# Final scale-and-add of the first four batches split across ScalarE and GpSimd, with the mixing, gate/up and tail schedules reordered

A Trainium2 kernel in raw Bass, reviewed for correctness before it was run.

## The reference

~~~python
import numpy as np
import jax
import jax.numpy as jnp
def _softmax(x, axis=-1):
    return jax.nn.softmax(x, axis=axis)
def _gelu(x):
    return jax.nn.gelu(x, approximate=True)
def _silu(x):
    return jax.nn.silu(x)
def _sigmoid(x):
    return jax.nn.sigmoid(x)
def _layernorm(x, axis=-1, eps=1e-05):
    m = jnp.mean(x, axis=axis, keepdims=True)
    v = jnp.var(x, axis=axis, keepdims=True)
    return (x - m) / jnp.sqrt(v + eps)
def _scatter_add(tgt, idx, src, axis=0):
    return tgt.at[idx].add(src)
def _segment_sum(src, seg, n):
    return jax.ops.segment_sum(src, seg, n)
kernel_name = 'mk_flamingo_gated_d1_seqx_r8_bae4a1'
def setup_inputs(seed: int=0):
    np.random.seed(seed)
    _w = jnp.asarray
    def _rec_inputs():
        import jax
        import jax.numpy as jnp
        _rk = jax.random.key(seed)
        x = 0.0003765 + 1 * jax.random.normal(jax.random.fold_in(_rk, 1), (8, 128, 256), jnp.float32)
        _lenS = 128 - jax.random.randint(jax.random.fold_in(_rk, 7), (8,), 0, max(1, 128 // 4) + 1, jnp.int32)
        _lenS2 = 128 - jax.random.randint(jax.random.fold_in(_rk, 8), (8,), 0, max(1, 128 // 4) + 1, jnp.int32)
        _ctx_2048P = jax.random.normal(jax.random.fold_in(_rk, 11), (8, 16, 256), jnp.float32)
        _ctx_2048c = jax.random.dirichlet(jax.random.fold_in(_rk, 511), 0.3 * jnp.ones((16,), jnp.float32), (8, 128))
        _ctx_2048t = jnp.einsum('bsk,bkd->bsd', _ctx_2048c, _ctx_2048P)
        _ctx_2048t = _ctx_2048t * jax.lax.rsqrt(jnp.mean(jnp.square(_ctx_2048t)) + 1e-12) * 0.953939
        ctx_2048 = -0.000292821 + 1.00034 * (_ctx_2048t + 0.3 * jax.random.normal(jax.random.fold_in(_rk, 611), (8, 128, 256), jnp.float32))
        _g = jax.random.normal(jax.random.fold_in(_rk, 9001), (2, 1), jnp.float32)
        _g = jnp.sign(_g) * jnp.maximum(jnp.abs(_g), 1.0) + (_g == 0) * 1.0
        g_xattn = _g[0]
        g_ffn = _g[1]
        return (x, ctx_2048, g_xattn, g_ffn)
    x, ctx_2048, g_xattn, g_ffn = _rec_inputs()
    def _L0_xattn_setup():
        import jax, jax.numpy as jnp
        import numpy as np
        key = jax.random.key(seed)
        k1, k2, k3, k4, k5 = jax.random.split(key, 5)
        B, D_MODEL, L = (2, 128, 256)
        HEAD_DIM = 8
        H = D_MODEL // HEAD_DIM
        return {'k': jax.random.normal(k1, (B, D_MODEL, L), dtype=jnp.float32), 'v': jax.random.normal(k2, (B, D_MODEL, L), dtype=jnp.float32), 'q': jax.random.normal(k3, (B, D_MODEL, L), dtype=jnp.float32), 'ssm_kernel': jax.random.normal(k4, (H, L), dtype=jnp.float32), 'D': jax.random.normal(k5, (H,), dtype=jnp.float32), 'head_dim': HEAD_DIM}
    _L0_xattn_all = _L0_xattn_setup()
    _L0_xattn_in = {k: v for k, v in _L0_xattn_all.items() if k in ('ssm_kernel', 'D')}
    del _L0_xattn_all
    def _L0_ffn_setup():
        import jax, jax.numpy as jnp
        import numpy as np
        EPS = 1e-05
        def _quant_weight(w):
            scale = jnp.mean(jnp.abs(w)) + EPS
            wq = jnp.clip(jnp.round(w / scale), -1.0, 1.0) * scale
            return w + jax.lax.stop_gradient(wq - w)
        def _quant_act(x):
            scale = jnp.maximum(jnp.max(jnp.abs(x), axis=-1, keepdims=True), EPS) / 127.0
            xq = jnp.clip(jnp.round(x / scale), -128.0, 127.0) * scale
            return x + jax.lax.stop_gradient(xq - x)
        def bitlinear(x, w):
            return jnp.einsum('bsi,oi->bso', _quant_act(x), _quant_weight(w))
        key = jax.random.key(seed)
        k1, k2, k3, k4 = jax.random.split(key, 4)
        d_model, d_ff = (256, 1024)
        B, S = (4, 256)
        x = jax.random.normal(k1, (B, S, d_model), dtype=jnp.float32)
        w_gate = jax.random.normal(k2, (d_ff, d_model), dtype=jnp.float32) * 0.02
        w_up = jax.random.normal(k3, (d_ff, d_model), dtype=jnp.float32) * 0.02
        w_down = jax.random.normal(k4, (d_model, d_ff), dtype=jnp.float32) * 0.02
        return {'x': x, 'w_gate': w_gate, 'w_up': w_up, 'w_down': w_down}
    _L0_ffn_all = _L0_ffn_setup()
    _L0_ffn_in = {k: v for k, v in _L0_ffn_all.items() if k in ('w_gate', 'w_up', 'w_down')}
    del _L0_ffn_all
    return {'x': x, 'ctx_2048': ctx_2048, 'g_xattn': g_xattn, 'g_ffn': g_ffn, 'L0_xattn_ssm_kernel': _L0_xattn_in['ssm_kernel'], 'L0_xattn_D': _L0_xattn_in['D'], 'L0_ffn_w_gate': _L0_ffn_in['w_gate'], 'L0_ffn_w_up': _L0_ffn_in['w_up'], 'L0_ffn_w_down': _L0_ffn_in['w_down']}
def reference(x, ctx_2048, g_xattn, g_ffn, L0_xattn_ssm_kernel, L0_xattn_D, L0_ffn_w_gate, L0_ffn_w_up, L0_ffn_w_down):
    import jax
    import jax.numpy as jnp
    def _L0_xattn_ref(k, v, q, ssm_kernel, D, head_dim):
        import jax, jax.numpy as jnp
        import numpy as np
        B, HD, L = k.shape
        H = HD // head_dim
        fft_size = 2 * L
        k_ = k.reshape(B, H, head_dim, L)
        v_ = v.reshape(B, H, head_dim, L)
        q_ = q.reshape(B, H, head_dim, L)
        kv = jnp.einsum('bhil,bhjl->bijhl', k_, v_)
        kv_f = jnp.fft.rfft(kv, n=fft_size)
        kernel_f = jnp.fft.rfft(ssm_kernel, n=fft_size)
        y = jnp.fft.irfft(kv_f * kernel_f, n=fft_size)[..., :L]
        out = y + kv * D[None, None, None, :, None]
        out = jnp.einsum('bijhl,bhil->bjhl', out, q_)
        out = jnp.transpose(out, (0, 2, 1, 3)).reshape(B, H * head_dim, L)
        return out.astype(k.dtype)
    def _L0_ffn_ref(x, w_gate, w_up, w_down):
        import jax, jax.numpy as jnp
        import numpy as np
        EPS = 1e-05
        def _quant_weight(w):
            scale = jnp.mean(jnp.abs(w)) + EPS
            wq = jnp.clip(jnp.round(w / scale), -1.0, 1.0) * scale
            return w + jax.lax.stop_gradient(wq - w)
        def _quant_act(x):
            scale = jnp.maximum(jnp.max(jnp.abs(x), axis=-1, keepdims=True), EPS) / 127.0
            xq = jnp.clip(jnp.round(x / scale), -128.0, 127.0) * scale
            return x + jax.lax.stop_gradient(xq - x)
        def bitlinear(x, w):
            return jnp.einsum('bsi,oi->bso', _quant_act(x), _quant_weight(w))
        gate = jax.nn.sigmoid(bitlinear(x, w_gate))
        up = bitlinear(x, w_up)
        h = gate * up
        return bitlinear(h, w_down)
    x = x + jnp.tanh(g_xattn[0]) * _L0_xattn_ref(ctx_2048, ctx_2048, _layernorm(x, axis=-1), L0_xattn_ssm_kernel, L0_xattn_D, 8)
    x = x + jnp.tanh(g_ffn[0]) * _L0_ffn_ref(_layernorm(x, axis=-1), L0_ffn_w_gate, L0_ffn_w_up, L0_ffn_w_down)
    return x
_drawn_inputs = setup_inputs
def setup_inputs(seed=0):
    import zlib
    import numpy as np
    out = dict(_drawn_inputs(seed))
    spreads = {}
    factors = {'L0_ffn_w_gate': 8.0, 'L0_ffn_w_up': 8.0, 'L0_ffn_w_down': 8.0}
    for name, (base, spread) in spreads.items():
        noise = np.random.default_rng([zlib.crc32(name.encode()), seed]).standard_normal(out[name].shape)
        drawn = base * np.exp(spread * noise) if base else spread * noise
        out[name] = jnp.asarray(drawn.astype(out[name].dtype))
    for name, factor in factors.items():
        out[name] = (out[name] * factor).astype(out[name].dtype)
    return out
~~~

## The kernel before

This version passed the check below.

~~~python
from contextlib import ExitStack
import concourse.bass as bass
from concourse import mybir
ALU = mybir.AluOpType
ACT = mybir.ActivationFunctionType
F32 = mybir.dt.float32
BF16 = mybir.dt.bfloat16
AX_X = mybir.AxisListType.X
LN_EPS = 1e-5
Q_EPS = 1e-5
ROUND = 12582912.0
P = 128
HD = 8
HB = HD // 2
PAIRS = 3 * HB * HB
GH = 4
def gated_block(nc, x, ctx_in, g_xattn, g_ffn, filt, D, w_gate, w_up, w_down, out):
    B, S, L = x.shape
    H = filt.shape[0]
    F = w_gate.shape[0]
    NH = 2
    BH = B // NH
    NP = B // 2
    LB = L // P
    KT = L // P
    FT = F // P
    NG = H // GH
    ROWS = LB * BH
    SLOTS = HD
    ACC = SLOTS // 4
    FW = 512
    NF = F // FW
    assert S == P and L == 2 * P and B == 8 and H * HD == P and F == 2 * FW
    with ExitStack() as ctx:
        def sb(name, shape, dt=F32):
            return ctx.enter_context(nc.sbuf_tensor(name, shape, dt))
        def ps(name, shape):
            return ctx.enter_context(nc.psum_tensor(name, shape, F32))
        def sem(name):
            return ctx.enter_context(nc.semaphore(name))
        x_sb = sb("x_sb", [P, B, L])
        ident = sb("ident", [P, P])
        flip = sb("flip", [P, P])
        identb = sb("identb", [P, P], BF16)
        skip = sb("skip", [H, 1])
        toep = sb("toep", [P, H, L])
        kT = sb("kT", [P, NH, NG, ROWS, GH, HD])
        qT = sb("qT", [P, NH, ROWS, H, HD])
        kk = sb("kk", [P, NH, NG, ROWS, GH, PAIRS])
        prod = sb("prod", [P, NH, SLOTS, ROWS, P])
        late = prod[:, 1].rearrange("p s r n -> p (s r n)")
        WN = F * L // P
        xn = late[:, WN:2 * WN].rearrange("p (b l) -> p b l", b=B)
        ctx_sb = sb("ctx_sb", [P, B, L])
        wint = [kT[:, 0].rearrange("p g r h i -> p (g r h i)").bitcast(BF16), sb("wint1", [P, WN], BF16)[:],
                sb("wint2", [P, WN], BF16)[:]]
        wgT = sb("wgT", [P, KT, F], BF16)
        wuT = sb("wuT", [P, KT, F], BF16)
        wdT = sb("wdT", [P, FT, L], BF16)
        x1 = ctx_sb
        ones = sb("ones", [P, P])
        free = kk[:, 0].rearrange("p g r h c -> p (g r h c)")
        ln2 = free[:, 0:B * L].rearrange("p (b l) -> p b l", b=B)
        xq = free[:, B * L:B * L * 3 // 2].bitcast(BF16).rearrange("p (b l) -> p b l", b=B)
        xqT = free[:, B * L * 3 // 2:2 * B * L].bitcast(BF16).rearrange("p (b k t) -> p b k t", b=B, k=KT)
        sig = sb("sig", [P, 2, FW])
        ffn = sb("ffn", [P, 2 * WN])
        hid = [ffn[:, 0:F], ffn[:, F:2 * F], free[:, 2 * B * L:2 * B * L + F], free[:, 2 * B * L + F:2 * B * L + 2 * F]]
        hq = ffn[:, 2 * F:3 * F].bitcast(BF16).rearrange("p (n f) -> p n f", n=2)
        hqT = ffn[:, 3 * F:4 * F].bitcast(BF16).rearrange("p (n f t) -> p n f t", n=2, t=P)
        wraw = [late[:, 0:WN], ffn[:, 0:WN], ffn[:, WN:2 * WN]]
        sigf = sig[:].rearrange("p n c -> p (n c)")
        filt_sb = sigf[0:H, 0:L]
        taps = sigf[0:H, L:2 * L + P]
        junk = sigf.bitcast(BF16)
        y_sb = x_sb
        gains = sb("gains", [P, 2])
        tg = sb("tg", [P, 2])
        warm = sb("warm", [P, 1])
        stats = sb("stats", [P, B, 6])
        mv = sb("mv", [P, B, 2])
        rstd = sb("rstd", [P, B])
        veps = sb("veps", [P, B])
        neghalf = sb("neghalf", [P, B])
        stats2 = sb("stats2", [P, B, 6])
        mv2 = sb("mv2", [P, B, 2])
        rstd2 = sb("rstd2", [P, B])
        veps2 = sb("veps2", [P, B])
        negmean = sb("negmean", [P, BH])
        wabs = sb("wabs", [P, 3])
        wscale = sb("wscale", [P, 3])
        winv = sb("winv", [P, 3])
        dscale = sb("dscale", [P, 1])
        roundc = sb("roundc", [P, 1])
        unround = sb("unround", [P, 1])
        amax = sb("amax", [P, B])
        xs = sb("xs", [P, B])
        xinv = sb("xinv", [P, B])
        xrec = sb("xrec", [P, B])
        gs = sb("gs", [P, B])
        us = sb("us", [P, B])
        hm = sb("hm", [P, B])
        hs = sb("hs", [P, B])
        xam = sb("xam", [P, B])
        hrec = sb("hrec", [P, B])
        hinv = sb("hinv", [P, B])
        os_ = sb("os_", [P, B])
        taps_dram = nc.dram_tensor("taps_dram", (H, P + L), F32, kind="Internal").ap()
        conv = ps("conv", [P, 3, 512])
        gate = ps("gate", [P, 512])
        up = ps("up", [P, 2, 512])
        tr = ps("tr", [P, 512])
        acc = ps("acc", [P, 512])
        early = [gate[:], up[:, 0, :], up[:, 1, :], acc[:]]
        turned = [b.bitcast(BF16) for b in early[0:3]]
        s_ctx = [sem(f"ctx_loaded{i}") for i in range(NH)]
        s_x = [sem(f"x_loaded{i}") for i in range(NH)]
        s_taps = sem("taps_loaded")
        s_skip = sem("skip_loaded")
        s_tapsz = sem("taps_cleared")
        s_tapsd = sem("taps_added")
        s_tapsw = sem("taps_written")
        s_toep = [sem(f"toep_loaded{i}") for i in range(NG)]
        s_g = sem("gains_loaded")
        s_w = [sem(f"w_loaded{i}") for i in range(3)]
        s_const = sem("constants_set")
        s_ident = sem("ident_set")
        s_tg = sem("tanh_done")
        s_st = sem("ln1_stats")
        s_mv = sem("ln1_meanvar")
        s_rs = sem("ln1_rstd")
        s_vp = sem("ln1_veps")
        s_xn = sem("ln1_done")
        s_early = sem("early_transposed")
        s_earlyc = sem("early_copied")
        s_kk0 = sem("first_pairs_formed")
        s_kk = sem("pairs_formed")
        s_conv = sem("head_convolved")
        s_prod = sem("head_products")
        s_add1 = sem("addends_halved_once")
        s_add = sem("addends_halved")
        s_wabs = sem("w_abs_summed")
        s_wsum = sem("w_abs_total")
        s_wsc = sem("w_scales")
        s_dsc = sem("down_scale")
        s_wround = sem("w_rounded")
        s_wT = sem("w_turned")
        s_wTc = sem("w_turned_copied")
        s_wint = sem("w_integers")
        s_mix = sem("pair_mixed")
        s_x1 = sem("residual_done")
        s_mv2 = sem("ln2_meanvar")
        s_ln2 = sem("x_scale_chain")
        s_gs = sem("gate_scale_done")
        s_nm = sem("negated_mean")
        s_center = sem("x1_centred")
        s_xinv = sem("x_inverse_scale")
        s_lnr = sem("x_rounded")
        s_vp2 = sem("ln2_veps")
        s_rs2 = sem("ln2_rstd")
        s_xq = sem("x_quantised")
        s_xqp = sem("xq_transposed")
        s_xqT = sem("xq_copied")
        s_gate = sem("gate_done")
        s_up = sem("up_done")
        s_sig = sem("sigmoid_done")
        s_hid = sem("hidden_done")
        s_hch = sem("hidden_scale_chain")
        s_os = sem("out_scale_done")
        s_hr = sem("hidden_rounded")
        s_hq = sem("hidden_quantised")
        s_hp = sem("hidden_transposed")
        s_hT = sem("hidden_copied")
        s_y = sem("ffn_done")
        s_fin = sem("final_done")
        s_out = sem("out_stored")
        block = ctx.enter_context(nc.Block())
        WSUM_AT = {0: 6, 1: 9, 2: 14}
        TURN_W_AT = {0: -1, 1: 1, 2: 5}
        DVE_PAIRS = {(0, 0): 1, (0, 2): 2, (1, 0): 3}
        POOL_PAIRS = {(0, 1): 1, (0, 3): 2, (1, 1): 3, (1, 2): 4, (1, 3): 5}
        MIX_AT = 3
        XQ_AT = 12
        GU_AT = {0: 13, 1: 15}
        @block.sync
        def _(sp):
            def load_half(dst, src, s, done):
                sp.dma_start(dst[:, s * BH:(s + 1) * BH, :],
                             src[s * BH:(s + 1) * BH].rearrange("b p l -> p b l")).then_inc(done, 16)
            sp.dma_start(filt_sb, filt).then_inc(s_taps, 16)
            load_half(ctx_sb, ctx_in, 0, s_ctx[0])
            load_half(x_sb, x, 0, s_x[0])
            sp.wait_ge(s_tapsd, 2)
            sp.dma_start(taps_dram, taps).then_inc(s_tapsw, 16)
            load_half(ctx_sb, ctx_in, 1, s_ctx[1])
            sp.wait_ge(s_tapsw, 16)
            def load_toep(g):
                sp.dma_start(toep[:, g * GH:(g + 1) * GH], bass.AP(
                    taps_dram.tensor, g * GH * (P + L), [[1, P], [P + L, GH], [1, L]])).then_inc(s_toep[g], 16)
            def load_weight(i, w):
                sp.dma_start(wraw[i].rearrange("p (t d) -> p t d", d=w.shape[1]),
                             w.rearrange("(t p) d -> p t d", p=P)).then_inc(s_w[i], 16)
            load_toep(0)
            load_half(x_sb, x, 1, s_x[1])
            load_toep(1)
            load_weight(0, w_gate)
            load_toep(2)
            load_weight(1, w_up)
            load_toep(3)
            load_weight(2, w_down)
            for t in range(B):
                sp.wait_ge(s_fin, t + 1)
                sp.dma_start(out[t], y_sb[:, t, :]).then_inc(s_out, 16)
            sp.wait_ge(s_out, 16 * B)
        def hidden_bank(t):
            return (tr[:] if t < BH or t % 2 == 0 else conv[:, 0, :]).bitcast(BF16)
        def xq_bank(n):
            return (tr[:], conv[:, 2, :], tr[:])[n].bitcast(BF16)
        def out_bank(t):
            return (acc[:] if t < BH or t % 2 == 0 else conv[:, 1, :])[:, 0:L]
        def gate_bank(n):
            return gate[:] if n < NF * BH or n % 2 == 0 else conv[:, 2, :]
        def mix_bank(p):
            return (acc[:], tr[:], conv[:, 0, :], conv[:, 1, :])[p]
        def form_pairs(eng, s, g):
            kg = kT[:, s, g].rearrange("p r h i -> p (r h) i")
            og = kk[:, s, g].rearrange("p r h c -> p (r h) c")
            n = ROWS * GH
            for blk, i0, j0 in ((0, 0, 0), (1, HB, HB), (2, 0, HB)):
                o = og[:, :, blk * HB * HB:(blk + 1) * HB * HB].rearrange("p n (i j) -> p n i j", i=HB)
                a = kg[:, :, i0:i0 + HB].unsqueeze(3).to_broadcast([P, n, HB, HB])
                b = kg[:, :, j0:j0 + HB].unsqueeze(2).to_broadcast([P, n, HB, HB])
                last = eng.tensor_tensor(o, a, b, ALU.mult)
            return last
        @block.gpsimd
        def _(pool):
            pool.dma_start(skip[:], D.unsqueeze(1)).then_inc(s_skip, 16)
            nc.gpsimd.memset(ident[:], 0.0).then_inc(s_const, 1)
            nc.gpsimd.memset(identb[:], 0.0).then_inc(s_const, 1)
            nc.gpsimd.memset(flip[:], 0.0).then_inc(s_const, 1)
            pool.wait_ge(s_const, 3)
            nc.gpsimd.affine_select(out=ident[:], in_=ident[:], compare_op=ALU.not_equal, fill=1.0,
                                    base=0, pattern=[[-1, P]], channel_multiplier=1).then_inc(s_ident, 1)
            nc.gpsimd.affine_select(out=identb[:], in_=identb[:], compare_op=ALU.not_equal, fill=1.0,
                                    base=0, pattern=[[-1, P]], channel_multiplier=1).then_inc(s_ident, 1)
            nc.gpsimd.affine_select(out=flip[:], in_=flip[:], compare_op=ALU.not_equal, fill=1.0,
                                    base=1 - P, pattern=[[1, P]], channel_multiplier=1).then_inc(s_ident, 1)
            pool.dma_start(gains[:, 0:1], g_xattn.unsqueeze(0).to_broadcast([P, 1])).then_inc(s_g, 16)
            pool.dma_start(gains[:, 1:2], g_ffn.unsqueeze(0).to_broadcast([P, 1])).then_inc(s_g, 16)
            nc.gpsimd.memset(neghalf[:], -0.5).then_inc(s_const, 1)
            nc.gpsimd.memset(ones[:], 1.0).then_inc(s_const, 1)
            pool.wait_ge(s_const, 5)
            def rstd_of_half(s):
                pool.wait_ge(s_vp, s + 1)
                half = slice(s * BH, (s + 1) * BH)
                nc.gpsimd.tensor_tensor(rstd[:, half], veps[:, half], neghalf[:, half], ALU.pow).then_inc(s_rs, 1)
            def pairs(s, g):
                form_pairs(nc.gpsimd, s, g).then_inc(s_kk, 1)
            halved = [0]
            def halve(s, h0, n=GH):
                pool.wait_ge(s_prod, s * H + h0 + n)
                c = slice(h0 * HD, (h0 + n) * HD)
                lo = prod[:, s, 0:4, :, c].rearrange("p s r (h a j) -> p (s r) h a j", a=2, j=HB)
                hi = prod[:, s, 4:8, :, c].rearrange("p s r (h a j) -> p (s r) h a j", a=2, j=HB)
                for a in range(2):
                    nc.gpsimd.tensor_tensor(lo[:, :, :, a], lo[:, :, :, a], hi[:, :, :, 1 - a], ALU.add).then_inc(s_add1, 1)
                halved[0] += 1
                pool.wait_ge(s_add1, 2 * halved[0])
                nc.gpsimd.tensor_tensor(prod[:, s, 0:2, :, c], prod[:, s, 0:2, :, c], prod[:, s, 2:4, :, c],
                                        ALU.add).then_inc(s_add, 1)
            def rstd_of(n, b0, nb):
                pool.wait_ge(s_vp2, n + 1)
                nc.gpsimd.tensor_tensor(rstd2[:, b0:b0 + nb], veps2[:, b0:b0 + nb], neghalf[:, 0:nb],
                                        ALU.pow).then_inc(s_rs2, 1)
            def integers(t):
                pool.wait_ge(s_hr, t + 1)
                if t >= 2:
                    pool.wait_ge(s_hp, t - 1)
                nc.gpsimd.tensor_scalar(hq[:, t % 2, :], hid[t % 4], -ROUND, 1.0, ALU.add,
                                        ALU.mult).then_inc(s_hq, 1)
            rstd_of_half(0)
            pool.wait_ge(s_earlyc, 2)
            pairs(0, 1)
            pairs(0, 3)
            rstd_of_half(1)
            halve(0, 0)
            pairs(1, 1)
            halve(0, 4)
            halve(0, 8)
            halve(0, 12, 2)
            halve(0, 14, 2)
            pairs(1, 2)
            rstd_of(0, 0, 4)
            pairs(1, 3)
            halve(1, 0)
            halve(1, 4)
            halve(1, 8)
            halve(1, 12, 2)
            halve(1, 14, 2)
            integers(0)
            integers(1)
            rstd_of(1, 4, 2)
            rstd_of(2, 6, 2)
            for t in range(2, B):
                integers(t)
        @block.scalar
        def _(act):
            def copy_k(n, s, lb):
                act.wait_ge(s_early, n + 1)
                nc.scalar.copy(kT[:, s, :, lb * BH:(lb + 1) * BH].rearrange("p g b h i -> p b g (h i)"),
                               early[n % 4].rearrange("p (b g c) -> p b g c", b=BH, g=NG)).then_inc(s_earlyc, 1)
            def copy_q(n, s, lb):
                act.wait_ge(s_early, n + 1)
                nc.scalar.copy(qT[:, s, lb * BH:(lb + 1) * BH].rearrange("p b h i -> p (b h i)"),
                               early[n % 4]).then_inc(s_earlyc, 1)
            def sum_abs(i):
                act.wait_ge(s_w[i], 16)
                if i:
                    act.wait_ge(s_wabs, i)
                else:
                    act.wait_ge(s_tapsw, 16)
                nc.scalar.activation(junk, wraw[i], ACT.Abs, accum_out=wabs[:, i:i + 1]).then_inc(s_wabs, 1)
            def round_weight(i):
                act.wait_ge(s_wsc, 2 * (i + 1))
                nc.scalar.activation(wraw[i], wraw[i], ACT.Identity, bias=roundc[:],
                                     scale=winv[:, i:i + 1]).then_inc(s_wround, 1)
            def sign_weight(i):
                act.wait_ge(s_wround, i + 1)
                if i == 0:
                    act.wait_ge(s_kk, NG // 2)
                    act.wait_ge(s_kk0, NG // 2)
                nc.scalar.activation(wint[i], wraw[i], ACT.Sign, bias=unround[:]).then_inc(s_wint, 1)
            def copy_weight(i):
                for c in range(2):
                    n = 2 * i + c
                    act.wait_ge(s_wT, n + 1)
                    dst = (wgT, wuT)[i][:, c, :] if i < 2 else \
                        wdT[:, c * 4:(c + 1) * 4, :].rearrange("p f o -> p (f o)")
                    nc.scalar.copy(dst, turned[n % 3]).then_inc(s_wTc, 1)
            act.wait_ge(s_tapsz, 3)
            nc.scalar.activation(warm[:], roundc[:], ACT.Sigmoid)
            for lb in range(LB):
                copy_k(lb, 0, lb)
            for lb in range(LB):
                copy_k(2 + lb, 1, lb)
            act.wait_ge(s_g, 32)
            nc.scalar.activation(tg[:], gains[:], ACT.Tanh).then_inc(s_tg, 1)
            act.wait_ge(s_tapsz, 3)
            for lb in range(LB):
                copy_q(4 + lb, 0, lb)
            sum_abs(0)
            for lb in range(LB):
                copy_q(6 + lb, 1, lb)
            sum_abs(1)
            round_weight(0)
            sign_weight(0)
            sum_abs(2)
            round_weight(1)
            sign_weight(1)
            copy_weight(0)
            round_weight(2)
            sign_weight(2)
            copy_weight(1)
            copy_weight(2)
            act.wait_ge(s_nm, 1)
            for b in range(BH):
                nc.scalar.activation(ln2[:, b], x1[:, b], ACT.Identity, bias=negmean[:, b:b + 1]).then_inc(s_center, 1)
            act.wait_ge(s_xinv, 1)
            for b in range(BH):
                nc.scalar.activation(ln2[:, b], ln2[:, b], ACT.Identity, bias=roundc[:],
                                     scale=xinv[:, b:b + 1]).then_inc(s_lnr, 1)
            act.wait_ge(s_lnr, BH)
            nc.scalar.activation(xq[:, 0:BH].rearrange("p b l -> p (b l)"), ln2[:, 0:BH].rearrange("p b l -> p (b l)"),
                                 ACT.Identity, bias=unround[:]).then_inc(s_xq, 1)
            def copy_xq(n, b0, nb):
                act.wait_ge(s_xqp, n + 1)
                nc.scalar.copy(xqT[:, b0:b0 + nb].rearrange("p b k t -> p (b k t)"), xq_bank(n)[:, 0:nb * L]).then_inc(s_xqT, 1)
            def sigmoid(t):
                for f in range(NF):
                    n = NF * t + f
                    act.wait_ge(s_gate, n + 1)
                    if n >= 2:
                        act.wait_ge(s_hid, n - 1)
                    nc.scalar.activation(sig[:, n % 2, :], gate_bank(n), ACT.Sigmoid,
                                         scale=gs[:, t:t + 1]).then_inc(s_sig, 1)
            def round_hidden(t):
                act.wait_ge(s_hch, 4 * (t + 1))
                nc.scalar.activation(hid[t % 4], hid[t % 4], ACT.Identity, bias=roundc[:],
                                     scale=hinv[:, t:t + 1]).then_inc(s_hr, 1)
            def copy_hidden(t):
                act.wait_ge(s_hp, t + 1)
                if t >= 2:
                    act.wait_ge(s_y, t - 1)
                nc.scalar.copy(hqT[:, t % 2].rearrange("p f t -> p (f t)"), hidden_bank(t)).then_inc(s_hT, 1)
            act.wait_ge(s_wabs, 3)
            act.wait_ge(s_gs, 1)
            copy_xq(0, 0, 4)
            sigmoid(0)
            sigmoid(1)
            round_hidden(0)
            copy_hidden(0)
            sigmoid(2)
            round_hidden(1)
            copy_hidden(1)
            sigmoid(3)
            round_hidden(2)
            round_hidden(3)
            copy_hidden(2)
            copy_xq(1, 4, 2)
            act.wait_ge(s_gs, 2)
            copy_hidden(3)
            sigmoid(4)
            copy_xq(2, 6, 2)
            sigmoid(5)
            round_hidden(4)
            act.wait_ge(s_gs, 3)
            sigmoid(6)
            copy_hidden(4)
            round_hidden(5)
            sigmoid(7)
            copy_hidden(5)
            round_hidden(6)
            copy_hidden(6)
            round_hidden(7)
            copy_hidden(7)
        @block.vector
        def _(dve):
            nc.vector.memset(taps, 0.0).then_inc(s_tapsz, 1)
            nc.vector.memset(roundc[:], ROUND).then_inc(s_tapsz, 1)
            nc.vector.memset(unround[:], -ROUND).then_inc(s_tapsz, 1)
            dve.wait_ge(s_taps, 16)
            dve.wait_ge(s_skip, 16)
            dve.wait_ge(s_tapsz, 3)
            nc.vector.tensor_copy(taps[:, 0:L], filt_sb[:, ::-1]).then_inc(s_tapsd, 1)
            dve.wait_ge(s_tapsd, 1)
            nc.vector.tensor_tensor(taps[:, L - 1:L], taps[:, L - 1:L], skip[:], ALU.add).then_inc(s_tapsd, 1)
            def ln_stats(s):
                half = slice(s * BH, (s + 1) * BH)
                dve.wait_ge(s_x[s], 16)
                for b in range(s * BH, (s + 1) * BH):
                    nc.vector.bn_stats(stats[:, b], x_sb[:, b]).then_inc(s_st, 1)
                dve.wait_ge(s_st, (s + 1) * BH)
                for b in range(s * BH, (s + 1) * BH):
                    nc.vector.bn_aggr(mv[:, b], stats[:, b]).then_inc(s_mv, 1)
                dve.wait_ge(s_mv, (s + 1) * BH)
                nc.vector.tensor_scalar(veps[:, half], mv[:, half, 1], LN_EPS, None, ALU.add).then_inc(s_vp, 1)
            def ln_apply(s):
                dve.wait_ge(s_rs, s + 1)
                for b in range(s * BH, (s + 1) * BH):
                    nc.vector.tensor_scalar(xn[:, b].rearrange("p (a l) -> p a l", a=LB)[:, :, ::-1],
                                            x_sb[:, b].rearrange("p (a l) -> p a l", a=LB), mv[:, b, 0:1],
                                            rstd[:, b:b + 1], ALU.subtract, ALU.mult).then_inc(s_xn, 1)
            ln_stats(0)
            dve.wait_ge(s_earlyc, 2)
            form_pairs(nc.vector, 0, 0).then_inc(s_kk0, 1)
            ln_apply(0)
            form_pairs(nc.vector, 0, 2).then_inc(s_kk0, 1)
            ln_stats(1)
            def products(s, h):
                n = s * H + h
                dve.wait_ge(s_conv, n + 1)
                z = conv[:, n % 3, 0:ROWS * PAIRS].rearrange("p (r c) -> p r c", r=ROWS)
                zac = z[:, :, 0:2 * HB * HB].rearrange("p r (i j) -> p r i j", i=HD)
                zb = z[:, :, 2 * HB * HB:PAIRS].rearrange("p r (i j) -> p r i j", i=HB)
                q = qT[:, s, :, h]
                pr = prod[:, s, :, :, h * HD:(h + 1) * HD].rearrange("p s r j -> p r s j")
                nc.vector.tensor_tensor(pr[:, :, :, 0:HB], q.unsqueeze(3).to_broadcast([P, ROWS, HD, HB]),
                                        zac, ALU.mult)
                nc.vector.tensor_tensor(pr[:, :, 0:HB, HB:HD], q[:, :, 0:HB].unsqueeze(3).to_broadcast([P, ROWS, HB, HB]),
                                        zb, ALU.mult)
                nc.vector.tensor_tensor(pr[:, :, HB:HD, HB:HD], q[:, :, HB:HD].unsqueeze(3).to_broadcast([P, ROWS, HB, HB]),
                                        zb.rearrange("p r i j -> p r j i"), ALU.mult).then_inc(s_prod, 1)
            def weight_scale(i):
                dve.wait_ge(s_wsum, i + 1)
                c = slice(i, i + 1)
                nc.vector.tensor_scalar(wscale[:, c], tr[:, c], 1.0 / (F * L), Q_EPS, ALU.mult, ALU.add).then_inc(s_wsc, 1)
                dve.wait_ge(s_wsc, 2 * i + 1)
                nc.vector.reciprocal(winv[:, c], wscale[:, c]).then_inc(s_wsc, 1)
            dve.wait_ge(s_earlyc, 6)
            for h in range(H):
                if h == 3:
                    ln_apply(1)
                if h == 9:
                    form_pairs(nc.vector, 1, 0).then_inc(s_kk0, 1)
                for i in range(3):
                    if h == WSUM_AT[i] + 1:
                        weight_scale(i)
                products(0, h)
            dve.wait_ge(s_tg, 1)
            nc.vector.tensor_tensor(dscale[:], wscale[:, 2:3], tg[:, 1:2], ALU.mult).then_inc(s_dsc, 1)
            dve.wait_ge(s_wint, 1)
            def residual(p):
                dve.wait_ge(s_mix, p + 1)
                two = slice(2 * p, 2 * p + 2)
                nc.vector.scalar_tensor_tensor(
                    out=x1[:, two].rearrange("p b l -> p (b l)"), in0=mix_bank(p), scalar=tg[:, 0:1],
                    in1=x_sb[:, two].rearrange("p b l -> p (b l)"), op0=ALU.mult, op1=ALU.add).then_inc(s_x1, 1)
                dve.wait_ge(s_x1, p + 1)
                for b in (2 * p, 2 * p + 1):
                    nc.vector.bn_stats(stats2[:, b], x1[:, b]).then_inc(s_mv2, 1)
            def mean_var(b0, nb):
                dve.wait_ge(s_mv2, 2 * b0 + nb)
                for b in range(b0, b0 + nb):
                    nc.vector.bn_aggr(mv2[:, b], stats2[:, b]).then_inc(s_mv2, 1)
                dve.wait_ge(s_mv2, 2 * (b0 + nb))
                nc.vector.tensor_scalar(veps2[:, b0:b0 + nb], mv2[:, b0:b0 + nb, 1], LN_EPS, None, ALU.add).then_inc(s_vp2, 1)
            ln2_steps = [0]
            def quantise_first():
                bs = slice(0, BH)
                def step(ins):
                    ins.then_inc(s_ln2, 1)
                    ln2_steps[0] += 1
                    dve.wait_ge(s_ln2, ln2_steps[0])
                dve.wait_ge(s_center, BH)
                step(nc.vector.tensor_reduce(amax[:, bs], ln2[:, bs], AX_X, ALU.max, apply_absolute_value=True))
                dve.wait_ge(s_rs2, 1)
                step(nc.vector.tensor_tensor(xam[:, bs], amax[:, bs], rstd2[:, bs], ALU.mult))
                step(nc.vector.tensor_scalar(xs[:, bs], xam[:, bs], Q_EPS, 1.0 / 127, ALU.max, ALU.mult))
                step(nc.vector.reciprocal(xrec[:, bs], xs[:, bs]))
                nc.vector.tensor_tensor(xinv[:, bs], xrec[:, bs], rstd2[:, bs], ALU.mult).then_inc(s_xinv, 1)
                nc.vector.tensor_scalar(gs[:, bs], xs[:, bs], wscale[:, 0:1], None, ALU.mult).then_inc(s_gs, 1)
                step(nc.vector.tensor_scalar(us[:, bs], xs[:, bs], wscale[:, 1:2], None, ALU.mult))
            def quantise_x(n, b0, nb):
                bs = slice(b0, b0 + nb)
                def step(ins, wait=True):
                    ins.then_inc(s_ln2, 1)
                    ln2_steps[0] += 1
                    if wait:
                        dve.wait_ge(s_ln2, ln2_steps[0])
                for b in range(b0, b0 + nb):
                    step(nc.vector.tensor_scalar(ln2[:, b], x1[:, b], mv2[:, b, 0:1], None, ALU.subtract), b == b0 + nb - 1)
                step(nc.vector.tensor_reduce(amax[:, bs], ln2[:, bs], AX_X, ALU.max, apply_absolute_value=True))
                dve.wait_ge(s_rs2, n + 1)
                step(nc.vector.tensor_tensor(xam[:, bs], amax[:, bs], rstd2[:, bs], ALU.mult))
                step(nc.vector.tensor_scalar(xs[:, bs], xam[:, bs], Q_EPS, 1.0 / 127, ALU.max, ALU.mult))
                step(nc.vector.reciprocal(xrec[:, bs], xs[:, bs]))
                step(nc.vector.tensor_tensor(xinv[:, bs], xrec[:, bs], rstd2[:, bs], ALU.mult))
                for b in range(b0, b0 + nb):
                    step(nc.vector.tensor_scalar(ln2[:, b], ln2[:, b], xinv[:, b:b + 1], ROUND, ALU.mult, ALU.add),
                         b == b0 + nb - 1)
                nc.vector.tensor_scalar(xq[:, bs].rearrange("p b l -> p (b l)"), ln2[:, bs].rearrange("p b l -> p (b l)"),
                                        -ROUND, None, ALU.add).then_inc(s_xq, 1)
                nc.vector.tensor_scalar(gs[:, bs], xs[:, bs], wscale[:, 0:1], None, ALU.mult).then_inc(s_gs, 1)
                step(nc.vector.tensor_scalar(us[:, bs], xs[:, bs], wscale[:, 1:2], None, ALU.mult), False)
            def hidden(t):
                for f in range(NF):
                    n = NF * t + f
                    dve.wait_ge(s_sig, n + 1)
                    dve.wait_ge(s_up, n + 1)
                    if t >= 4:
                        dve.wait_ge(s_hq, t - 3)
                    elif n == 0:
                        dve.wait_ge(s_wint, 3)
                    nc.vector.tensor_tensor(hid[t % 4][:, f * FW:(f + 1) * FW], up[:, n % 2, :],
                                            sig[:, n % 2, :], ALU.mult).then_inc(s_hid, 1)
                dve.wait_ge(s_hid, NF * (t + 1))
                c = slice(t, t + 1)
                def step(k, ins):
                    ins.then_inc(s_hch, 1)
                    dve.wait_ge(s_hch, 4 * t + k)
                dve.wait_ge(s_ln2, us_ready[t])
                step(1, nc.vector.tensor_reduce(hm[:, c], hid[t % 4], AX_X, ALU.max, apply_absolute_value=True))
                step(2, nc.vector.tensor_scalar(hs[:, c], hm[:, c], us[:, c], Q_EPS, ALU.mult, ALU.max))
                step(3, nc.vector.reciprocal(hrec[:, c], hs[:, c]))
                nc.vector.tensor_scalar(hinv[:, c], hrec[:, c], us[:, c], 127.0, ALU.mult, ALU.mult).then_inc(s_hch, 1)
                nc.vector.tensor_scalar(os_[:, c], hs[:, c], dscale[:], 1.0 / 127, ALU.mult, ALU.mult).then_inc(s_os, 1)
            def final(t):
                dve.wait_ge(s_y, t + 1)
                dve.wait_ge(s_os, t + 1)
                nc.vector.scalar_tensor_tensor(
                    out=y_sb[:, t], in0=out_bank(t), scalar=os_[:, t:t + 1],
                    in1=x1[:, t], op0=ALU.mult, op1=ALU.add).then_inc(s_fin, 1)
            us_ready = {}
            for k in range(H):
                products(1, k)
                if k == MIX_AT:
                    residual(0)
                if k == MIX_AT + 1:
                    residual(1)
                    mean_var(0, 4)
                    nc.vector.tensor_scalar(negmean[:], mv2[:, 0:BH, 0], -1.0, None, ALU.mult).then_inc(s_nm, 1)
                if k == MIX_AT + 3:
                    quantise_first()
                    us_ready |= {t: ln2_steps[0] for t in range(4)}
            hidden(0)
            hidden(1)
            residual(2)
            mean_var(4, 2)
            residual(3)
            mean_var(6, 2)
            hidden(2)
            final(0)
            quantise_x(1, 4, 2)
            us_ready |= {t: ln2_steps[0] for t in (4, 5)}
            hidden(3)
            final(1)
            quantise_x(2, 6, 2)
            final(2)
            us_ready |= {t: ln2_steps[0] for t in (6, 7)}
            hidden(4)
            final(3)
            hidden(5)
            hidden(6)
            final(4)
            hidden(7)
            final(5)
            final(6)
            final(7)
        @block.tensor
        def _(pe):
            def turn_input(n, src, b0, lb):
                if n >= 4:
                    pe.wait_ge(s_earlyc, n - 3)
                for i in range(BH):
                    block_in = src[:, b0 + i, lb * P:(lb + 1) * P]
                    last = nc.tensor.transpose(early[n % 4][:, i * P:(i + 1) * P], block_in, ident[:])
                last.then_inc(s_early, 1)
            pe.wait_ge(s_ident, 3)
            pe.wait_ge(s_ctx[0], 16)
            for lb in range(LB):
                turn_input(lb, ctx_sb, 0, lb)
            pe.wait_ge(s_ctx[1], 16)
            for lb in range(LB):
                turn_input(2 + lb, ctx_sb, BH, lb)
            def convolve(s, h):
                n = s * H + h
                if h % GH == 0:
                    g = h // GH
                    if s == 0:
                        pe.wait_ge(s_toep[g], 16)
                    if (s, g) in DVE_PAIRS:
                        pe.wait_ge(s_kk0, DVE_PAIRS[s, g])
                    else:
                        pe.wait_ge(s_kk, POOL_PAIRS[s, g])
                if n >= 3:
                    pe.wait_ge(s_prod, n - 2)
                z = conv[:, n % 3, 0:ROWS * PAIRS]
                pairs = kk[:, s, h // GH, :, h % GH, :]
                half = BH * PAIRS
                nc.tensor.matmul(z[:, half:2 * half], toep[:, h, 0:P], pairs[:, 0:BH], start=True, stop=False,
                                 skip_group_check=True)
                nc.tensor.matmul(z, toep[:, h, P:L], pairs, start=False, stop=True,
                                 skip_group_check=True).then_inc(s_conv, 1)
            def sum_weight(i):
                pe.wait_ge(s_wabs, i + 1)
                pe.wait_ge(s_const, 5)
                if i:
                    pe.wait_ge(s_wsc, 2 * i - 1)
                nc.tensor.matmul(tr[:, i:i + 1], ones[:], wabs[:, i:i + 1], start=True, stop=True).then_inc(s_wsum, 1)
            def turn_weight(i):
                pe.wait_ge(s_wint, i + 1)
                for c in range(2):
                    n = 2 * i + c
                    if n >= 3:
                        pe.wait_ge(s_wTc, n - 2)
                    for q in range(8):
                        if i < 2:
                            src = wint[i][:, q * L + c * P:q * L + (c + 1) * P]
                        else:
                            f, o = c * 4 + q // 2, q % 2
                            src = wint[i][:, o * F + f * P:o * F + (f + 1) * P]
                        last = nc.tensor.transpose(turned[n % 3][:, q * P:(q + 1) * P], src, identb[:])
                    last.then_inc(s_wT, 1)
            pe.wait_ge(s_xn, BH)
            for lb in range(LB):
                turn_input(4 + lb, xn, 0, lb)
            for h in range(H):
                convolve(0, h)
                if h == 5:
                    pe.wait_ge(s_xn, 2 * BH)
                    for lb in range(LB):
                        turn_input(6 + lb, xn, BH, lb)
                for i in range(3):
                    if h == WSUM_AT[i]:
                        sum_weight(i)
            pe.wait_ge(s_earlyc, 8)
            turn_weight(0)
            def mix(p):
                s = p // 2
                pe.wait_ge(s_add, (NG + 1) * (s + 1))
                dst = mix_bank(p)
                for i in range(2):
                    for lb in range(LB):
                        c = (i * LB + lb) * P
                        for a in range(ACC):
                            last = nc.tensor.matmul(dst[:, c:c + P], prod[:, s, a, lb * BH + 2 * (p % 2) + i, :], flip[:],
                                                    start=(a == 0), stop=(a == ACC - 1))
                last.then_inc(s_mix, 1)
            def turn_xq(n, b0, nb):
                pe.wait_ge(s_xq, n + 1)
                if n == 2:
                    pe.wait_ge(s_hT, BH)
                for b in range(nb):
                    for k in range(KT):
                        c = (b * KT + k) * P
                        last = nc.tensor.transpose(xq_bank(n)[:, c:c + P], xq[:, b0 + b, k * P:(k + 1) * P], identb[:])
                last.then_inc(s_xqp, 1)
            def gate_up(t):
                if t in (0, 4, 6):
                    pe.wait_ge(s_xqT, {0: 1, 4: 2, 6: 3}[t])
                if t == 0:
                    pe.wait_ge(s_wTc, 6)
                for f in range(NF):
                    n = NF * t + f
                    if n:
                        pe.wait_ge(s_sig, n if n <= NF * BH else n - 1)
                    for k in range(KT):
                        last = nc.tensor.matmul(gate_bank(n), xqT[:, t, k, :], wgT[:, k, f * FW:(f + 1) * FW],
                                                start=(k == 0), stop=(k == KT - 1))
                    last.then_inc(s_gate, 1)
                    if n >= 2:
                        pe.wait_ge(s_hid, n - 1)
                    for k in range(KT):
                        last = nc.tensor.matmul(up[:, n % 2, :], xqT[:, t, k, :], wuT[:, k, f * FW:(f + 1) * FW],
                                                start=(k == 0), stop=(k == KT - 1))
                    last.then_inc(s_up, 1)
            def turn_hidden(t):
                pe.wait_ge(s_hq, t + 1)
                for f in range(FT):
                    last = nc.tensor.transpose(hidden_bank(t)[:, f * P:(f + 1) * P], hq[:, t % 2, f * P:(f + 1) * P], identb[:])
                last.then_inc(s_hp, 1)
            def down(t):
                pe.wait_ge(s_hT, t + 1)
                if 0 < t <= BH:
                    pe.wait_ge(s_fin, t)
                elif t > BH + 1:
                    pe.wait_ge(s_fin, t - 1)
                elif t == 0:
                    pe.wait_ge(s_x1, 2)
                for f in range(FT):
                    last = nc.tensor.matmul(out_bank(t), hqT[:, t % 2, f, :], wdT[:, f, :],
                                            start=(f == 0), stop=(f == FT - 1))
                last.then_inc(s_y, 1)
            for k in range(H):
                convolve(1, k)
                for i in range(3):
                    if k == TURN_W_AT[i]:
                        turn_weight(i)
                if k == MIX_AT:
                    mix(0)
                    mix(1)
                if k == XQ_AT:
                    turn_xq(0, 0, 4)
                for t in range(BH):
                    if k == GU_AT.get(t):
                        gate_up(t)
            pe.wait_ge(s_prod, 2 * H)
            mix(2)
            mix(3)
            turn_hidden(0)
            gate_up(2)
            down(0)
            pe.wait_ge(s_hT, 1)
            turn_hidden(1)
            gate_up(3)
            down(1)
            pe.wait_ge(s_hT, 2)
            turn_hidden(2)
            down(2)
            pe.wait_ge(s_hT, 3)
            turn_hidden(3)
            turn_xq(1, 4, 2)
            gate_up(4)
            down(3)
            turn_xq(2, 6, 2)
            gate_up(5)
            pe.wait_ge(s_xqT, 3)
            gate_up(6)
            turn_hidden(4)
            down(4)
            gate_up(7)
            pe.wait_ge(s_x1, 4)
            turn_hidden(5)
            down(5)
            pe.wait_ge(s_hT, 5)
            turn_hidden(6)
            down(6)
            pe.wait_ge(s_hT, 6)
            turn_hidden(7)
            down(7)
_INS = ['x', 'ctx_2048', 'g_xattn', 'g_ffn', 'L0_xattn_ssm_kernel', 'L0_xattn_D', 'L0_ffn_w_gate', 'L0_ffn_w_up',
        'L0_ffn_w_down']
def kernel(**inputs):
    import numpy as np
    import concourse.bacc as bacc
    from concourse.bass_utils import run_bass_kernel_spmd
    nc = bacc.Bacc("TRN2", target_bir_lowering=False, num_devices=1)
    arrays, args = {}, []
    for name in _INS:
        a = np.ascontiguousarray(inputs[name])
        arrays[name] = a
        args.append(nc.dram_tensor(name, a.shape, mybir.dt.from_np(a.dtype), kind="ExternalInput").ap())
    x = inputs['x']
    args.append(nc.dram_tensor("out", x.shape, F32, kind="ExternalOutput").ap())
    gated_block(nc, *args)
    r = run_bass_kernel_spmd(nc, [arrays], core_ids=[0])
    return r.results[0]["out"]
~~~

## The change

The change takes the output step of batches 0 to 3 off VectorE. ScalarE scales the down-projection out of PSUM into `y_sb`, and GpSimd then adds the residual `x1`, so VectorE can go straight on to quantising and the hidden products. `mix(0)` is issued one head earlier and the first mixes one at a time, and the gate/up matmuls of batch 0 are spread over two convolution heads. The pair products, integer conversions, transposes and copies are reordered so each engine meets its inputs sooner.

~~~diff
--- before.py
+++ after.py
@@ -171,18 +171,20 @@
         s_hq = sem("hidden_quantised")
         s_hp = sem("hidden_transposed")
         s_hT = sem("hidden_copied")
         s_y = sem("ffn_done")
+        s_scaled = sem("out_scaled")
+        s_fin1 = sem("first_finals_done")
         s_fin = sem("final_done")
         s_out = sem("out_stored")
         block = ctx.enter_context(nc.Block())
         WSUM_AT = {0: 6, 1: 9, 2: 14}
         TURN_W_AT = {0: -1, 1: 1, 2: 5}
         DVE_PAIRS = {(0, 0): 1, (0, 2): 2, (1, 0): 3}
         POOL_PAIRS = {(0, 1): 1, (0, 3): 2, (1, 1): 3, (1, 2): 4, (1, 3): 5}
-        MIX_AT = 3
+        MIX_AT = 2
         XQ_AT = 12
-        GU_AT = {0: 13, 1: 15}
+        GU_AT = {14: (0, 0), 15: (0, 1)}
         @block.sync
         def _(sp):
             def load_half(dst, src, s, done):
                 sp.dma_start(dst[:, s * BH:(s + 1) * BH, :],
@@ -208,9 +210,12 @@
             load_weight(1, w_up)
             load_toep(3)
             load_weight(2, w_down)
             for t in range(B):
-                sp.wait_ge(s_fin, t + 1)
+                if t < BH:
+                    sp.wait_ge(s_fin1, t + 1)
+                else:
+                    sp.wait_ge(s_fin, t + 1 - BH)
                 sp.dma_start(out[t], y_sb[:, t, :]).then_inc(s_out, 16)
             sp.wait_ge(s_out, 16 * B)
         def hidden_bank(t):
             return (tr[:] if t < BH or t % 2 == 0 else conv[:, 0, :]).bitcast(BF16)
@@ -277,32 +282,43 @@
                 if t >= 2:
                     pool.wait_ge(s_hp, t - 1)
                 nc.gpsimd.tensor_scalar(hq[:, t % 2, :], hid[t % 4], -ROUND, 1.0, ALU.add,
                                         ALU.mult).then_inc(s_hq, 1)
+            def add_residual(t):
+                pool.wait_ge(s_scaled, t + 1)
+                nc.gpsimd.tensor_tensor(y_sb[:, t], y_sb[:, t], x1[:, t], ALU.add).then_inc(s_fin1, 1)
             rstd_of_half(0)
             pool.wait_ge(s_earlyc, 2)
             pairs(0, 1)
             pairs(0, 3)
             rstd_of_half(1)
+            pool.wait_ge(s_earlyc, 4)
+            pairs(1, 1)
             halve(0, 0)
-            pairs(1, 1)
             halve(0, 4)
             halve(0, 8)
             halve(0, 12, 2)
             halve(0, 14, 2)
             pairs(1, 2)
+            pairs(1, 3)
             rstd_of(0, 0, 4)
-            pairs(1, 3)
             halve(1, 0)
             halve(1, 4)
             halve(1, 8)
             halve(1, 12, 2)
             halve(1, 14, 2)
             integers(0)
-            integers(1)
             rstd_of(1, 4, 2)
             rstd_of(2, 6, 2)
-            for t in range(2, B):
+            integers(1)
+            integers(2)
+            add_residual(0)
+            add_residual(1)
+            integers(3)
+            add_residual(2)
+            integers(4)
+            add_residual(3)
+            for t in range(5, B):
                 integers(t)
         @block.scalar
         def _(act):
             def copy_k(n, s, lb):
@@ -391,8 +407,13 @@
                 act.wait_ge(s_hp, t + 1)
                 if t >= 2:
                     act.wait_ge(s_y, t - 1)
                 nc.scalar.copy(hqT[:, t % 2].rearrange("p f t -> p (f t)"), hidden_bank(t)).then_inc(s_hT, 1)
+            def scale_out(t):
+                act.wait_ge(s_y, t + 1)
+                act.wait_ge(s_os, t + 1)
+                act.wait_ge(s_x1, t // 2 + 1)
+                nc.scalar.activation(y_sb[:, t], out_bank(t), ACT.Identity, scale=os_[:, t:t + 1]).then_inc(s_scaled, 1)
             act.wait_ge(s_wabs, 3)
             act.wait_ge(s_gs, 1)
             copy_xq(0, 0, 4)
             sigmoid(0)
@@ -401,19 +422,23 @@
             copy_hidden(0)
             sigmoid(2)
             round_hidden(1)
             copy_hidden(1)
+            scale_out(0)
             sigmoid(3)
             round_hidden(2)
+            copy_xq(1, 4, 2)
+            scale_out(1)
+            copy_hidden(2)
             round_hidden(3)
-            copy_hidden(2)
-            copy_xq(1, 4, 2)
             act.wait_ge(s_gs, 2)
+            sigmoid(4)
             copy_hidden(3)
-            sigmoid(4)
-            copy_xq(2, 6, 2)
+            scale_out(2)
             sigmoid(5)
             round_hidden(4)
+            scale_out(3)
+            copy_xq(2, 6, 2)
             act.wait_ge(s_gs, 3)
             sigmoid(6)
             copy_hidden(4)
             round_hidden(5)
@@ -578,9 +603,9 @@
                 if k == MIX_AT + 1:
                     residual(1)
                     mean_var(0, 4)
                     nc.vector.tensor_scalar(negmean[:], mv2[:, 0:BH, 0], -1.0, None, ALU.mult).then_inc(s_nm, 1)
-                if k == MIX_AT + 3:
+                if k == MIX_AT + 4:
                     quantise_first()
                     us_ready |= {t: ln2_steps[0] for t in range(4)}
             hidden(0)
             hidden(1)
@@ -588,18 +613,14 @@
             mean_var(4, 2)
             residual(3)
             mean_var(6, 2)
             hidden(2)
-            final(0)
             quantise_x(1, 4, 2)
             us_ready |= {t: ln2_steps[0] for t in (4, 5)}
             hidden(3)
-            final(1)
             quantise_x(2, 6, 2)
-            final(2)
             us_ready |= {t: ln2_steps[0] for t in (6, 7)}
             hidden(4)
-            final(3)
             hidden(5)
             hidden(6)
             final(4)
             hidden(7)
@@ -694,14 +715,14 @@
                     for k in range(KT):
                         c = (b * KT + k) * P
                         last = nc.tensor.transpose(xq_bank(n)[:, c:c + P], xq[:, b0 + b, k * P:(k + 1) * P], identb[:])
                 last.then_inc(s_xqp, 1)
-            def gate_up(t):
+            def gate_up(t, fs=range(NF)):
                 if t in (0, 4, 6):
                     pe.wait_ge(s_xqT, {0: 1, 4: 2, 6: 3}[t])
                 if t == 0:
                     pe.wait_ge(s_wTc, 6)
-                for f in range(NF):
+                for f in fs:
                     n = NF * t + f
                     if n:
                         pe.wait_ge(s_sig, n if n <= NF * BH else n - 1)
                     for k in range(KT):
@@ -721,11 +742,11 @@
                 last.then_inc(s_hp, 1)
             def down(t):
                 pe.wait_ge(s_hT, t + 1)
                 if 0 < t <= BH:
-                    pe.wait_ge(s_fin, t)
+                    pe.wait_ge(s_scaled, t)
                 elif t > BH + 1:
-                    pe.wait_ge(s_fin, t - 1)
+                    pe.wait_ge(s_fin, t - 1 - BH)
                 elif t == 0:
                     pe.wait_ge(s_x1, 2)
                 for f in range(FT):
                     last = nc.tensor.matmul(out_bank(t), hqT[:, t % 2, f, :], wdT[:, f, :],
@@ -737,14 +758,16 @@
                     if k == TURN_W_AT[i]:
                         turn_weight(i)
                 if k == MIX_AT:
                     mix(0)
+                if k == MIX_AT + 1:
                     mix(1)
                 if k == XQ_AT:
                     turn_xq(0, 0, 4)
-                for t in range(BH):
-                    if k == GU_AT.get(t):
-                        gate_up(t)
+                if k in GU_AT:
+                    t, f = GU_AT[k]
+                    gate_up(t, [f])
+            gate_up(1)
             pe.wait_ge(s_prod, 2 * H)
             mix(2)
             mix(3)
             turn_hidden(0)
@@ -753,18 +776,18 @@
             pe.wait_ge(s_hT, 1)
             turn_hidden(1)
             gate_up(3)
             down(1)
+            turn_xq(1, 4, 2)
             pe.wait_ge(s_hT, 2)
             turn_hidden(2)
+            gate_up(4)
             down(2)
             pe.wait_ge(s_hT, 3)
             turn_hidden(3)
-            turn_xq(1, 4, 2)
-            gate_up(4)
+            gate_up(5)
             down(3)
             turn_xq(2, 6, 2)
-            gate_up(5)
             pe.wait_ge(s_xqT, 3)
             gate_up(6)
             turn_hidden(4)
             down(4)
~~~

## The check

The check is the build for the chip, then a run in the instruction-level simulator with its race detector on. The run must end, and the outputs must be finite and agree with the reference within bounds. The ways it can end:

A. it passes
B. a data race: two accesses to the same memory (SBUF, PSUM or DRAM) that nothing orders, a PSUM bank conflict among them
C. a semaphore race: a wait that different increments can meet, or an increment or clear that is not ordered with a wait and can change what the wait sees
D. deadlock or hang: instructions wait on each other for ever, whether the build finds the cycle, the simulator stops, or the run times out
E. NaN or inf turns up in an output or on the way
F. wrong values: finite, but they differ from the reference by more than the check allows
G. a read of memory that was never written or still holds another tile's data, or an access out of bounds
H. the build refuses the kernel: no space, an operand or instruction that the hardware rules do not allow, or a check of the builder such as low-precision accumulation
I. the chip stops the program with an error

## The review, before the run

**`y_sb`/`x_sb` (riskiest: a new writer on aliased memory).** `scale_out(t)` writes `x_sb[:, t]`, which `residual(t//2)` reads on VectorE. `act.wait_ge(s_x1, t // 2 + 1)` orders that. The earlier `bn_stats` and `ln_apply` reads precede it on the same in-order queue. `residual(2)` and `residual(3)` read only batches 4 to 7, which `scale_out` never writes.

`add_residual(t)` waits `s_scaled >= t+1`. It reads `x1` with no wait on `s_x1`, but the order carries through ScalarE's wait. The stores use `s_fin1` 1..4, then `s_fin` 1..4. Only Pool increments the first and only VectorE the second.

**`acc` bank.** `down(0)` waits `s_x1` 2, after `residual(0)` has read `mix(0)`. `down(1..4)` wait `s_scaled` 1..4, so each follows the ScalarE read of the previous batch. `down(6)` waits `s_fin` 6-1-4=1, which is `final(4)`. `down(7)` waits 2, which is `final(5)` and the right event for `conv[:, 1]`. `down(5)` needs only `s_x1` 4, waited before `turn_hidden(5)`.

**`tr` bank.**
- `mix(1)` follows `weight_scale(2)`, because `s_add` 5 needs `s_prod` 16.
- `turn_xq(0)` follows `residual(1)` through `s_nm`, the centring and `s_xq`.
- `turn_hidden(0)` follows `copy_xq(0)` through the `s_xqT` 1 wait in `gate_up(0)`.
- `turn_hidden(1..3)` wait `s_hT` 1..3, `turn_xq(2)` waits `s_hT` 4, and `turn_hidden(4)` comes after `s_xqT` 3.

**`conv[:, 2]`.** `turn_xq(1)` now runs before `turn_hidden(2)`, still after `s_prod` 32. The next writer is gate n=9 in `gate_up(4)`, which waits `s_xqT` 2.

**Split `gate_up`.** f=0 at k=14 waits `s_xqT` 1 and `s_wTc` 6. f=1 at k=15 waits `s_sig` 1, which `sigmoid(0)` gives after gate 1. `gate_up(1)` needs `s_hid` 1, which comes after `products(1, 15)`. `convolve(1, 15)` is already issued by then, so there is no cycle.

**Pool order.** `pairs(1,1)` moved ahead of `halve(0,0)`, losing its indirect protection. The new `pool.wait_ge(s_earlyc, 4)` covers both `copy_k` writes of half 1. The order of `s_kk` still matches `POOL_PAIRS` 1..5. `rstd_of(0)` after `pairs(1,3)` still gives `s_rs2` 1, and those pairs wait on nothing later.

**Deadlock trace of the tail.**
- `scale_out(0)` needs `s_y` 1. `down(0)` needs `s_hT` 1 and is queued before `turn_hidden(1)` on PE.
- `integers(1)` now sits behind `rstd_of(2)`. That needs `residual(3)`, whose `mix(3)` needs only `s_add` 10 and comes before `turn_hidden(0)` on PE.
- `copy_xq(1)` needs `turn_xq(1)`, behind `down(1)`, which needs `s_scaled` 1, already given. `scale_out(1)` then has `s_y` 2.
- `integers(3)` sits behind `add_residual(1)`, with `s_scaled` 2 given before `round_hidden(3)`.
- `copy_hidden(3)` needs `turn_hidden(3)`, behind `down(2)`, with `s_hT` 3 and `s_scaled` 2 both earlier on ScalarE.
- `scale_out(3)` precedes `copy_xq(2)`. `down(3)` precedes `turn_xq(2)` and needs `s_hT` 4 and `s_scaled` 3, both available.
- `integers(4)` needs `s_scaled` 3 and `s_hr` 5. `down(4)` needs `s_scaled` 4. From there the order is the old one.

**Other buffers.** `hq` keeps its `s_hp` t-1 wait, `hqT` its `s_y` t-1, `hid` its `s_hq` t-3, and `sig` its `s_hid` n-1. `us_ready` is set before `hidden(4)` is built.

**Aliases.** `ln2` in `kk[:, 0]` is first written after `s_nm`, which follows every `convolve(0, h)`.

**Legality and numerics.** Pool touches SBUF only and ScalarE reads PSUM, as the Trainium skill's "PSUM — Partial Sum Buffer" page requires. The default bias with a pointer scale was already used by the Sigmoid calls.

The least trusted place is the ScalarE/Pool/PE ring around `s_scaled`, `s_hq` and `s_hT`; the trace closes it.

A 91%, B 3%, C 1%, D 3%, E 0.3%, F 1%, G 0.3%, H 0.3%, I 0.1%.

Forecast: A

## The result

The version passed the check.

## An earlier try

An earlier version of this change deadlocked:

~~~text
DeadlockException: Deadlock detected!
simulate(): machine quiescent with 32 timeline(s) still parked — deadlock:
  core 0 I-1172: parked on DeviceAcquire { device: Engine { engine: PE, component: WAIT_STAGE }, role: OTHER, parts: DeviceParts { mask: 65535, mode: 0 } }
  core 0 I-1172: parked on SemWait { wait: SyncWait { sync_type: semaphore, id: 166, ant_name: Some("out_scaled"), wait_mode: sem_ge_imm, wait_value: Some(1), wait_reg: None }, receive_overhead_ns: 29 }
  core 0 I-1173: parked on DeviceAcquire { device: Engine { engine: PE, component: WAIT_STAGE }, role: OTHER, parts: DeviceParts { mask: 65535, mode: 0 } }
  core 0 I-1174: parked on DeviceAcquire { device: Engine { engine: PE, component: WAIT_STAGE }, role: OTHER, parts: DeviceParts { mask: 65535, mode: 0 } }
  core 0 I-1175: parked on DeviceAcquire { device: Engine { engine: PE, component: WAIT_STAGE }, role: OTHER, parts: DeviceParts { mask: 65535, mode: 0 } }
  core 0 I-1176: parked on DeviceAcquire { device: Engine { engine: PE, component: WAIT_STAGE }, role: OTHER, parts: DeviceParts { mask: 65535, mode: 0 } }
[cut]
~~~

From that version to this one:

~~~diff
--- before.py
+++ after.py
@@ -423,14 +423,14 @@
             sigmoid(2)
             round_hidden(1)
             copy_hidden(1)
+            scale_out(0)
             sigmoid(3)
             round_hidden(2)
             copy_xq(1, 4, 2)
-            scale_out(0)
+            scale_out(1)
             copy_hidden(2)
             round_hidden(3)
             act.wait_ge(s_gs, 2)
-            scale_out(1)
             sigmoid(4)
             copy_hidden(3)
             scale_out(2)
@@ -604,7 +604,7 @@
                     residual(1)
                     mean_var(0, 4)
                     nc.vector.tensor_scalar(negmean[:], mv2[:, 0:BH, 0], -1.0, None, ALU.mult).then_inc(s_nm, 1)
-                if k == MIX_AT + 3:
+                if k == MIX_AT + 4:
                     quantise_first()
                     us_ready |= {t: ln2_steps[0] for t in range(4)}
             hidden(0)
@@ -759,6 +759,7 @@
                         turn_weight(i)
                 if k == MIX_AT:
                     mix(0)
+                if k == MIX_AT + 1:
                     mix(1)
                 if k == XQ_AT:
                     turn_xq(0, 0, 4)
~~~

## Which parts matter

Each of these was run through the same check:

- the change without its part at lines 301 to 416 (from `integers(1)`) of the kernel before: deadlocked ("DeadlockException: Deadlock detected! / simulate(): machine quiescent with 29 timeline(s) still parked — deadlock: /   core 0 I-1148: parked on DeviceAcquire { device: Engine { engine: PE, component: WAIT_STAGE }, role: OTHER, parts: DeviceParts { mask: 65535, mode: 0 } }")

## Why

**The ScalarE/PE ring around `s_scaled`.** A wrong order here stops the kernel, as the earlier try shows.

- In that version ScalarE's order was `copy_xq(1, 4, 2)`, then `scale_out(0)`. PE's order was `down(1)`, then `turn_xq(1, 4, 2)`.
- `down(1)` waits on `pe.wait_ge(s_scaled, t)` with t=1. Only `scale_out(0)` can supply that increment, and it stood behind `copy_xq(1, 4, 2)`.
- `copy_xq(1, 4, 2)` waits for `s_xqp` 2, which `turn_xq(1, 4, 2)` gives. That stood behind `down(1)`, so the ring closed.
- The log agrees: instruction I-1172 is parked on PE, on `out_scaled` with `wait_value: Some(1)`.

The version that passed puts `scale_out(0)` straight after `copy_hidden(1)`. By then `s_y` 1 has been given, because `copy_hidden(1)` needs `turn_hidden(1)`, which follows `down(0)` on PE. `s_os` 1 comes from `hidden(0)` on VectorE, which waits on nothing later in this ring. So `down(1)` is freed before ScalarE reaches `copy_xq(1, 4, 2)`.

The same rule holds further on. `scale_out(1)` follows `copy_xq(1, 4, 2)` and frees `down(2)`. `scale_out(2)` frees `down(3)`. `scale_out(3)` stands before `copy_xq(2, 6, 2)`, whose `turn_xq(2, 6, 2)` follows `down(3)`. By the code, `down(3)` waits for `s_hT` 4 and `s_scaled` 3, neither of which `scale_out(3)` gives, so swapping `scale_out(3)` with `copy_xq(2, 6, 2)` would close no such ring. That swap was not run.

**The run with a part left out.** Lines 301 to 416 of the old kernel span the Pool tail, the definition of `scale_out` and the ScalarE order. Without them nothing increments `s_scaled` or `s_fin1`, while `down(1)` and the stores still wait for them. That run deadlocked. Its printed line names no semaphore, so that PE parked at `down(1)` is read from the code. The run shows that this part is needed as a whole; that the missing increments stopped it is read from the code, and the run says nothing about their finer order.

**The `acc` bank.** `down(1)` to `down(4)` wait for `s_scaled` 1 to 4, so each starts after ScalarE has read the previous batch. From t=6 the wait becomes `pe.wait_ge(s_fin, t - 1 - BH)`: `down(6)` waits for 1, `final(4)`, and `down(7)` for 2, `final(5)`. Leaving out `- BH` would have asked `down(6)` for five finals where VectorE gives only four in all. That is a hang by the counts; not run.

**`y_sb` over `x_sb`.** The two are the same memory. `scale_out` waits `act.wait_ge(s_x1, t // 2 + 1)`, so the residual has read those batches first. `add_residual` reads `x1` under `s_scaled` alone, and the order on `s_x1` carries through ScalarE.

**Two semaphores for the stores.** Pool alone increments `s_fin1` and VectorE alone increments `s_fin`. On one shared counter, `final(4)` could stand in for a late `add_residual` and release a store early; not run.

**`pairs(1, 1)` moved ahead of `halve(0, 0)`.** It used to inherit its order from `halve`'s wait on `s_prod`. The new `pool.wait_ge(s_earlyc, 4)` covers both copies of the second half's `kT`. The `s_kk` order still matches `POOL_PAIRS`. Without the wait nothing would order Pool's read after ScalarE's write; not run.

**What the evidence does not settle.** Between the earlier try and this one, `scale_out(1)`, `mix(1)` and `quantise_first` also moved. By the code, moving `scale_out(0)` alone breaks the ring, and the other three look like scheduling choices. They were not run separately.

## On a chip

No chip run is shown, so the speed is open. The Trainium skill's "GPSIMD Engine Reference" says that a two-input add there takes about twice VectorE's time and shares SBUF interfaces with it, so a simulator pass does not show whether moving the residual add to Pool pays.

## The review in hindsight

The forecast was right. The deciding step was "`copy_xq(1)` needs `turn_xq(1)`, behind `down(1)`, which needs `s_scaled` 1, already given." It placed the ScalarE copy behind `scale_out(0)` and the PE transpose behind `down(1)`, then checked that the increment came first. That is the ring on which the earlier try stopped, with the order the other way round.

The review also named the ScalarE/Pool/PE ring around `s_scaled`, `s_hq` and `s_hT` as the least trusted place, and the run with the Pool and ScalarE part left out deadlocked too. It caught the new `s_earlyc` wait that replaced the indirect protection of `pairs(1,1)`, and it checked the rebased `s_fin` counts with numbers. No real flaw shows in it.

## What to carry to other kernels

When work moves to another in-order engine, write both engines' queues side by side at each new semaphore. The new increment must not stand behind a wait whose producer stands behind the wait it is meant to free; here one misplaced `scale_out(0)` was enough to stop the machine. Once the work has moved, recount every wait on the old semaphore, and check that each instruction moved earlier still has a wait for the inputs it used to get indirectly.
